# First raw version of the fused post-LN kernel: five hand-synchronised engine programs, a two-tile software pipeline, top-k threshold search, ternary FFN and three layer norms

A Trainium2 kernel in raw Bass, reviewed for correctness before it was run.

## The reference

~~~python
import numpy as np
import jax
import jax.numpy as jnp
def _softmax(x, axis=-1):
    return jax.nn.softmax(x, axis=axis)
def _gelu(x):
    return jax.nn.gelu(x, approximate=True)
def _silu(x):
    return jax.nn.silu(x)
def _sigmoid(x):
    return jax.nn.sigmoid(x)
def _layernorm(x, axis=-1, eps=1e-05):
    m = jnp.mean(x, axis=axis, keepdims=True)
    v = jnp.var(x, axis=axis, keepdims=True)
    return (x - m) / jnp.sqrt(v + eps)
def _scatter_add(tgt, idx, src, axis=0):
    return tgt.at[idx].add(src)
def _segment_sum(src, seg, n):
    return jax.ops.segment_sum(src, seg, n)
kernel_name = 'mk_seq_postln_d1_jaxref_r4_28171b'
def setup_inputs(seed: int=0):
    np.random.seed(seed)
    _w = jnp.asarray
    def _L0_attn_setup():
        import jax, jax.numpy as jnp
        import numpy as np
        ETA = 0.01
        ALPHA = 0.95
        THRESHOLD = 1.0
        B, S, IN, OUT = (4, 512, 512, 512)
        def _reference_tuple_inner(x, W, target_W, delta_W):
            y = jnp.einsum('bsi,oi->bso', x, W + delta_W)
            predicted = jnp.einsum('bsi,oi->bso', x, target_W)
            teach = y - predicted
            surprise = jnp.mean(jnp.linalg.norm(teach, axis=-1))
            denom = jnp.float32(B * S)
            delta = jnp.einsum('bso,bsi->oi', teach, x) / denom
            new_delta_W = jnp.where(surprise > THRESHOLD, ALPHA * delta_W + ETA * delta, delta_W)
            return (y, new_delta_W)
        key = jax.random.key(seed)
        k1, k2, k3, k4 = jax.random.split(key, 4)
        bound = 1.0 / np.sqrt(IN)
        x = jax.random.normal(k1, (B, S, IN), dtype=jnp.float32)
        W = jax.random.uniform(k2, (OUT, IN), jnp.float32, -bound, bound)
        target_W = jax.random.uniform(k3, (OUT, IN), jnp.float32, -bound, bound)
        delta_W = 0.01 * jax.random.normal(k4, (OUT, IN), dtype=jnp.float32)
        return {'x': x, 'W': W, 'target_W': target_W, 'delta_W': delta_W}
    _L0_attn_in = _L0_attn_setup()
    def _L0_ffn_setup():
        import jax, jax.numpy as jnp
        import numpy as np
        TARGET_SPARSITY = 0.9
        LN_EPS = 1e-05
        def ternary_quant(W):
            scale = jnp.mean(jnp.abs(W))
            q = jnp.clip(jnp.round(W / (scale + 1e-08)), -1.0, 1.0) * scale
            return W + jax.lax.stop_gradient(q - W)
        def layernorm(x, gamma, beta):
            mu = jnp.mean(x, axis=-1, keepdims=True)
            var = jnp.var(x, axis=-1, keepdims=True)
            return (x - mu) * jax.lax.rsqrt(var + LN_EPS) * gamma + beta
        key = jax.random.key(seed)
        ks = jax.random.split(key, 3)
        B, S, D, N = (4, 512, 512, 2048)
        x = jax.random.normal(ks[0], (B, S, D), dtype=jnp.float32)
        W_syn = jax.random.normal(ks[1], (N, D), dtype=jnp.float32) * (1.0 / np.sqrt(D))
        b_syn = jnp.zeros((N,), dtype=jnp.float32)
        W_out = jax.random.normal(ks[2], (D, N), dtype=jnp.float32) * (1.0 / np.sqrt(N))
        b_out = jnp.zeros((D,), dtype=jnp.float32)
        gamma = jnp.ones((D,), dtype=jnp.float32)
        beta = jnp.zeros((D,), dtype=jnp.float32)
        return {'x': x, 'W_syn': W_syn, 'b_syn': b_syn, 'W_out': W_out, 'b_out': b_out, 'gamma': gamma, 'beta': beta}
    _L0_ffn_in = _L0_ffn_setup()
    _d = {'L0_attn_x': _L0_attn_in['x'], 'L0_attn_W': _L0_attn_in['W'], 'L0_attn_target_W': _L0_attn_in['target_W'], 'L0_attn_delta_W': _L0_attn_in['delta_W'], 'L0_ffn_W_syn': _L0_ffn_in['W_syn'], 'L0_ffn_b_syn': _L0_ffn_in['b_syn'], 'L0_ffn_W_out': _L0_ffn_in['W_out'], 'L0_ffn_b_out': _L0_ffn_in['b_out'], 'L0_ffn_gamma': _L0_ffn_in['gamma'], 'L0_ffn_beta': _L0_ffn_in['beta']}
    _x0 = _d['L0_attn_x']
    _d['L0_attn_x'] = jax.random.normal(jax.random.fold_in(jax.random.key(seed), 1), (8, 512, 512), dtype=_x0.dtype)
    del _x0
    return _d
def reference(L0_attn_x, L0_attn_W, L0_attn_target_W, L0_attn_delta_W, L0_ffn_W_syn, L0_ffn_b_syn, L0_ffn_W_out, L0_ffn_b_out, L0_ffn_gamma, L0_ffn_beta):
    def _L0_attn_ref(x, W, target_W, delta_W):
        import jax, jax.numpy as jnp
        import numpy as np
        ETA = 0.01
        ALPHA = 0.95
        THRESHOLD = 1.0
        B, S, IN, OUT = (4, 512, 512, 512)
        def _reference_tuple_inner(x, W, target_W, delta_W):
            y = jnp.einsum('bsi,oi->bso', x, W + delta_W)
            predicted = jnp.einsum('bsi,oi->bso', x, target_W)
            teach = y - predicted
            surprise = jnp.mean(jnp.linalg.norm(teach, axis=-1))
            denom = jnp.float32(B * S)
            delta = jnp.einsum('bso,bsi->oi', teach, x) / denom
            new_delta_W = jnp.where(surprise > THRESHOLD, ALPHA * delta_W + ETA * delta, delta_W)
            return (y, new_delta_W)
        return _reference_tuple_inner(x, W, target_W, delta_W)[0]
    def _L0_ffn_ref(x, W_syn, b_syn, W_out, b_out, gamma, beta):
        import jax, jax.numpy as jnp
        import numpy as np
        TARGET_SPARSITY = 0.9
        LN_EPS = 1e-05
        def ternary_quant(W):
            scale = jnp.mean(jnp.abs(W))
            q = jnp.clip(jnp.round(W / (scale + 1e-08)), -1.0, 1.0) * scale
            return W + jax.lax.stop_gradient(q - W)
        def layernorm(x, gamma, beta):
            mu = jnp.mean(x, axis=-1, keepdims=True)
            var = jnp.var(x, axis=-1, keepdims=True)
            return (x - mu) * jax.lax.rsqrt(var + LN_EPS) * gamma + beta
        B, S, D = x.shape
        N = W_syn.shape[0]
        x_flat = x.reshape(-1, D)
        z = x_flat @ ternary_quant(W_syn).T + b_syn
        k = max(1, int(N * (1.0 - TARGET_SPARSITY)))
        topv, _ = jax.lax.top_k(z, k)
        thresh = topv[:, -1:]
        hidden = jnp.where(z >= thresh, jax.nn.relu(z), 0.0)
        out = hidden @ ternary_quant(W_out).T + b_out
        out = out.reshape(B, S, D)
        return layernorm(x + out, gamma, beta)
    x = L0_attn_x
    x = _layernorm(x + _L0_attn_ref(x, L0_attn_W, L0_attn_target_W, L0_attn_delta_W), axis=-1)
    x = _layernorm(x + _L0_ffn_ref(x, L0_ffn_W_syn, L0_ffn_b_syn, L0_ffn_W_out, L0_ffn_b_out, L0_ffn_gamma, L0_ffn_beta), axis=-1)
    return x
_drawn_inputs = setup_inputs
def setup_inputs(seed=0):
    import zlib
    import numpy as np
    out = dict(_drawn_inputs(seed))
    spreads = {'L0_ffn_b_syn': (0.0, 0.1),
     'L0_ffn_b_out': (0.0, 0.1),
     'L0_ffn_gamma': (1.0, 0.2),
     'L0_ffn_beta': (0.0, 0.1)}
    factors = {}
    for name, (base, spread) in spreads.items():
        noise = np.random.default_rng([zlib.crc32(name.encode()), seed]).standard_normal(out[name].shape)
        drawn = base * np.exp(spread * noise) if base else spread * noise
        out[name] = jnp.asarray(drawn.astype(out[name].dtype))
    for name, factor in factors.items():
        out[name] = (out[name] * factor).astype(out[name].dtype)
    return out
~~~

## The kernel

A first version; none has passed the check yet.

The kernel processes 4096 tokens as 16 pairs of 128-row tiles and spreads each pair over several windows, so that the first matmul and layer norm, the threshold search, the selection, and the output matmul with the last two norms overlap across engines. The 204th-largest activation is found by five sign-count rounds shared by ScalarE and GpSimd, then a max-8 pick, with an exact fallback when the pick misses. Activations are split into fp16 high and low parts against ternary fp16 weights, so that matmuls stay fast and accurate. Every cross-engine dependency is an explicit counting semaphore, and the steady windows run in a hardware loop.

~~~python
import concourse.bass as bass
from concourse import mybir
from contextlib import ExitStack
FP32 = mybir.dt.float32
FP16 = mybir.dt.float16
I32 = mybir.dt.int32
ALU = mybir.AluOpType
ACT = mybir.ActivationFunctionType
P = 128
TOK, D, N = 4096, 512, 2048
TILES = TOK // P
PAIRS = TILES // 2
KD = D // P
KN = N // P
QB = 4
NQ = KN // QB
BANK = 512
HALF = N // 2
TOPK = max(1, int(N * (1.0 - 0.9)))
LN_EPS = 1e-5
X_SCALE = 512.0
H_LIMIT = 16384.0
ROUNDS = 5
SPREAD = 1.27
MIDDLE = TOPK - 4.5
SIGN_MID = 2 * MIDDLE - N
SLOPE = 0.9 / (2 * N * 0.1755)
DAMP = 0.4
T_MIN = 1e-18
LOWEST = -3.0e38
def postln_kernel(nc, x, xT, wT, dwT, w_synT, b_syn, w_outT, b_out, gamma, beta, out):
    ctx = ExitStack()
    with ctx:
        def sb(name, shape, dt=FP32):
            return ctx.enter_context(nc.sbuf_tensor(name, shape, dt))
        def pb(name, shape, dt=FP32):
            return ctx.enter_context(nc.psum_tensor(name, shape, dt))
        def sem(name):
            return ctx.enter_context(nc.semaphore(name))
        def sem2(name):
            return [sem(f"{name}{j}") for j in range(2)]
        ZS, XS = 3, 4
        zring = sb("zring", [P, ZS * 2 * N])
        w_sb = sb("w_sb", [P, N])
        h_sb = sb("h_sb", [P, 2 * N])
        junk = sb("junk", [P, N], FP16)
        t_syn = sb("t_syn", [P, KD, N], FP16)
        t_out = sb("t_out", [P, KN, D], FP16)
        weff = sb("weff", [P, KD, D])
        bias_z = sb("bias_z", [P, N])
        bout_bc = sb("bout_bc", [P, D])
        gamma_bc = sb("gamma_bc", [P, D])
        beta_bc = sb("beta_bc", [P, D])
        xT_sb = sb("xT_sb", [P, KD, 2 * P])
        x_sb = sb("x_sb", [P, 2, D])
        u_sb = sb("u_sb", [P, 2, D])
        x1_sb = sb("x1_sb", [P, 2, D])
        x1b = sb("x1b", [P, XS * 2 * D])
        x1g = sb("x1g", [P, XS * 2 * D])
        x1hi = sb("x1hi", [P, 2, KD, P], FP16)
        x1lo = sb("x1lo", [P, 2, KD, P], FP16)
        hhi = sb("hhi", [P, NQ, QB, P], FP16)
        hlo = sb("hlo", [P, NQ, QB, P], FP16)
        r_sb = sb("r_sb", [P, 2, D])
        v_sb = sb("v_sb", [P, 2, D])
        y_sb = sb("y_sb", [P, 2, D])
        ident = sb("ident", [P, P])
        ones = sb("ones", [P, P])
        place = sb("place", [P, 8])
        cst = sb("cst", [P, 2])
        st1, st2, st3 = (sb(f"st{k}", [P, 2, 6]) for k in (1, 2, 3))
        mv1, mv2, mv3 = (sb(f"mv{k}", [P, 2, 2]) for k in (1, 2, 3))
        rs1, rs2, rs3 = (sb(f"rs{k}", [P, 2, 2]) for k in (1, 2, 3))
        zsum = sb("zsum", [P, 2, 2])
        zsq = sb("zsq", [P, 2])
        tq = sb("tq", [P, 2, 8])
        negt = sb("negt", [P, 2])
        ngh = sb("ngh", [P, 2])
        dev = sb("dev", [P, 2, 2])
        signs = sb("signs", [P, 2])
        signs_fin = sb("signs_fin", [P, 2])
        t_fin = sb("t_fin", [P, 2])
        m8 = sb("m8", [P, 2, 8])
        pick = sb("pick", [P, 2, 8])
        hit = sb("hit", [P, 2])
        ok = sb("ok", [P, 2])
        thr = sb("thr", [P, 2])
        flag = sb("flag", [1, 2], I32)
        psyn = sb("psyn", [P, KD])
        pout = sb("pout", [P, 4])
        part = sb("part", [P, 2])
        sc = sb("sc", [P, 12])
        z_ps = pb("z_ps", [P, 2, HALF])
        tr_ps = [pb(f"tr_ps{k}", [P, BANK]) for k in range(2)]
        u_ps = pb("u_ps", [P, BANK])
        o_ps = pb("o_ps", [P, BANK])
        neg = x1b[:, 3 * 2 * D:3 * 2 * D + N // 2].bitcast(FP16)
        syn_in = [zring[:, k * N:(k + 1) * N] for k in range(KD)]
        out_in = [zring[:, (KD + k) * N:(KD + k + 1) * N] for k in range(2)] + \
                 [h_sb[:, k * N:(k + 1) * N] for k in range(2)]
        dw_in = w_sb[:, 0:KD * D].rearrange("p (k n) -> p k n", k=KD)
        x_loaded = sem("x_loaded")
        weff_loaded = sem("weff_loaded")
        syn_loaded = [sem(f"syn_loaded{k}") for k in range(KD)]
        out_loaded = [sem(f"out_loaded{k}") for k in range(4)]
        vec_loaded = sem("vec_loaded")
        bsyn_loaded = sem("bsyn_loaded")
        stored = sem("stored")
        consts_made = sem("consts_made")
        weff_made = sem("weff_made")
        abs_summed = sem("abs_summed")
        part_summed = sem("part_summed")
        sums_ready = sem("sums_ready")
        t_syn_made = sem("t_syn_made")
        t_out_made = sem("t_out_made")
        setup_step = sem("setup_step")
        pool_setup = sem("pool_setup")
        u_ready = sem("u_ready")
        u_read = sem("u_read")
        u_done = sem("u_done")
        ln1_bn = sem("ln1_bn")
        ln1_stats = sem("ln1_stats")
        ln1_rstd = sem("ln1_rstd")
        x1_ready = sem("x1_ready")
        x1_adds = sem("x1_adds")
        x1T_ready = sem("x1T_ready")
        x_hi = sem("x_hi")
        x_lo = sem("x_lo")
        z_ready = sem("z_ready")
        z_evac = sem("z_evac")
        squared = sem("squared")
        t_ready = sem2("t_ready")
        t_step = sem2("t_step")
        counted = sem2("counted")
        masked = sem("masked")
        max8_done = sem("max8_done")
        picked = sem("picked")
        hit_done = sem("hit_done")
        selected = sem("selected")
        flag_ready = sem("flag_ready")
        flag_read = sem("flag_read")
        fb_step = sem("fb_step")
        h_ready = sem("h_ready")
        hT_ready = sem("hT_ready")
        h_hi = sem("h_hi")
        h_lo = sem("h_lo")
        m3_done = sem("m3_done")
        o_read = sem("o_read")
        ln2_bn = sem("ln2_bn")
        ln2_stats = sem("ln2_stats")
        ln2_rstd = sem("ln2_rstd")
        centred = sem("centred")
        v_done = sem("v_done")
        ln3_bn = sem("ln3_bn")
        ln3_stats = sem("ln3_stats")
        ln3_rstd = sem("ln3_rstd")
        y_ready = sem("y_ready")
        eps_step = [sem(f"eps_step{k}") for k in range(3)]
        def wait(eng, s, value):
            if isinstance(value, int) and value <= 0:
                return
            eng.wait_ge(s, value)
        def wait_apart(eng, s, value):
            if not isinstance(value, int):
                eng.wait_ge(consts_made, 1)
            wait(eng, s, value)
        def zslot(pair, j):
            return (pair % ZS) * (2 * N) + j * N
        def xslot(pair, j):
            return (pair % XS) * (2 * D) + j * D
        def windows(eng, body, ahead=1):
            def stages(i):
                return (0 <= i + ahead < PAIRS, 0 <= i < PAIRS, 0 <= i - 1 < PAIRS, 0 <= i - 2 < PAIRS)
            full = [i for i in range(-1, PAIRS + 2) if all(stages(i))][1:]
            for i in range(-1, full[0]):
                body(i, *stages(i))
            with eng.Fori(full[0], full[-1] + 1) as i:
                body(i, True, True, True, True)
            for i in range(full[-1] + 1, PAIRS + 2):
                body(i, *stages(i))
        block = ctx.enter_context(nc.Block())
        @block.sync
        def _(sp):
            xT_v = xT.rearrange("(k p) t -> p k t", p=P)
            x_v = x.rearrange("(t p) d -> p t d", p=P)
            out_v = out.rearrange("(t p) d -> p t d", p=P)
            syn_v = w_synT.rearrange("(k p) n -> p k n", p=P)
            outw_v = w_outT.rearrange("(k p) d -> p k d", p=P)
            for k in range(KD):
                sp.dma_start(syn_in[k], syn_v[:, k, :]).then_inc(syn_loaded[k], 16)
            sp.dma_start(weff[:, :, :], wT.rearrange("(k p) n -> p k n", p=P)).then_inc(weff_loaded, 16)
            sp.dma_start(dw_in, dwT.rearrange("(k p) n -> p k n", p=P)).then_inc(weff_loaded, 16)
            def load(pair):
                wait(sp, x_loaded, 32 * pair)
                wait(sp, u_ready, 2 * pair)
                wait_apart(sp, u_read, 2 * pair)
                sp.dma_start(xT_sb[:, :, :], xT_v[:, :, bass.ds(pair * (2 * P), 2 * P)]).then_inc(x_loaded, 16)
                sp.dma_start(x_sb[:, :, :], x_v[:, bass.ds(pair * 2, 2), :]).then_inc(x_loaded, 16)
            load(0)
            sp.dma_start(bias_z[:, :], b_syn.rearrange("(a n) -> a n", a=1).broadcast_to([P, N])).then_inc(bsyn_loaded, 16)
            for k in range(4):
                dst = out_in[k].rearrange("p (c d) -> p c d", d=D)
                sp.dma_start(dst, outw_v[:, QB * k:QB * (k + 1), :]).then_inc(out_loaded[k], 16)
            for dst, src in ((bout_bc, b_out), (gamma_bc, gamma), (beta_bc, beta)):
                sp.dma_start(dst[:, :], src.rearrange("(a n) -> a n", a=1).broadcast_to([P, D])).then_inc(vec_loaded, 16)
            def body(i, A, B, S, Dd):
                if A:
                    load(i + 2)
                if Dd:
                    for j in range(2):
                        t = 2 * (i - 2) + j
                        wait(sp, y_ready, t + 1)
                        wait_apart(sp, stored, 16 * t)
                        sp.dma_start(out_v[:, t, :] if isinstance(t, int) else out_v[:, bass.ds(t, 1), :],
                                     y_sb[:, j, :] if isinstance(t, int) else y_sb[:, j:j + 1, :]).then_inc(stored, 16)
            windows(sp, body, ahead=2)
            sp.wait_ge(stored, 16 * TILES)
        @block.gpsimd
        def _(pool):
            g = nc.gpsimd
            g.memset(ident[:, :], 0.0).then_inc(pool_setup, 1)
            g.memset(ones[:, :], 1.0).then_inc(pool_setup, 1)
            g.memset(cst[:, 0:1], -0.5).then_inc(pool_setup, 1)
            g.memset(cst[:, 1:2], 0.5).then_inc(pool_setup, 1)
            for k in range(8):
                g.memset(place[:, k:k + 1], float(2 * (TOPK - 1 - k) - N)).then_inc(pool_setup, 1)
            pool.wait_ge(pool_setup, 12)
            g.affine_select(out=ident[:, :], in_=ident[:, :], compare_op=ALU.not_equal, fill=1.0, base=0,
                            pattern=[[-1, P]], channel_multiplier=1).then_inc(consts_made, 1)
            pool.wait_ge(consts_made, 1)
            def rstd(k, t, j, stats, mv, rs, done):
                wait_apart(pool, stats, t + 1)
                g.tensor_scalar(rs[:, j, 1:2], mv[:, j, 1:2], LN_EPS, None, ALU.add).then_inc(eps_step[k], 1)
                pool.wait_ge(eps_step[k], t + 1)
                g.tensor_tensor(rs[:, j, 0:1], rs[:, j, 1:2], cst[:, 0:1], ALU.pow).then_inc(done, 1)
            def first(pair, j):
                t = 2 * pair + j
                q = lambda c: tq[:, j, c:c + 1]
                wait_apart(pool, squared, t + 1)
                link(j, pair, g.tensor_tensor(q(0), zsum[:, j, 0:1], zsum[:, j, 1:2], ALU.add))
                link(j, pair, g.tensor_scalar(q(1), q(0), 1.0 / N, None, ALU.mult))
                link(j, pair, g.tensor_tensor(q(2), q(1), q(1), ALU.mult))
                link(j, pair, g.tensor_scalar(q(3), zsq[:, j:j + 1], 1.0 / N, q(2), ALU.mult, ALU.subtract))
                link(j, pair, g.tensor_scalar(q(4), q(3), 0.0, None, ALU.max))
                link(j, pair, g.tensor_tensor(q(5), q(4), cst[:, 1:2], ALU.pow))
                link(j, pair, g.tensor_scalar(q(6), q(5), SPREAD, q(1), ALU.mult, ALU.add))
                link(j, pair, g.tensor_scalar(ngh[:, j:j + 1], q(5), -SLOPE, None, ALU.mult))
                link(j, pair, g.tensor_scalar(dev[:, j, 0:1], q(5), 0.0, None, ALU.mult))
                g.tensor_scalar(negt[:, j:j + 1], q(6), -1.0, -T_MIN, ALU.mult, ALU.min).then_inc(t_ready[j], 1)
            def update(pair, j, r):
                q = lambda c: tq[:, j, c:c + 1]
                new, old = dev[:, j, r % 2:r % 2 + 1], dev[:, j, (r + 1) % 2:(r + 1) % 2 + 1]
                wait_apart(pool, counted[j], ROUNDS * pair + r)
                link(j, pair, g.tensor_scalar(new, signs[:, j:j + 1], -SIGN_MID, None, ALU.add))
                if r > 1:
                    link(j, pair, g.tensor_tensor(q(0), new, old, ALU.mult))
                    link(j, pair, g.tensor_scalar(q(1), q(0), 0.0, -DAMP, ALU.is_lt, ALU.mult))
                    link(j, pair, g.tensor_scalar(ngh[:, j:j + 1], q(1), 1.0, ngh[:, j:j + 1], ALU.add, ALU.mult))
                link(j, pair, g.tensor_tensor(q(2), new, new, ALU.mult))
                link(j, pair, g.tensor_scalar(q(3), q(2), 8.5 ** 2, ngh[:, j:j + 1], ALU.is_gt, ALU.mult))
                link(j, pair, g.tensor_scalar(q(4), new, q(3), negt[:, j:j + 1], ALU.mult, ALU.add))
                if r < ROUNDS - 1:
                    g.tensor_scalar(negt[:, j:j + 1], q(4), -T_MIN, None, ALU.min).then_inc(t_ready[j], 1)
                else:
                    link(j, pair, g.tensor_scalar(negt[:, j:j + 1], q(4), -T_MIN, None, ALU.min))
                    wait_apart(pool, selected, 2 * pair + j - 1)
                    g.tensor_scalar(t_fin[:, j:j + 1], negt[:, j:j + 1], -1.0, None, ALU.mult).then_inc(t_ready[j], 1)
            LINKS = 9 + 4 + 7 * (ROUNDS - 2) + 1
            nth = [0, 0]
            def link(j, pair, ins):
                nth[j] += 1
                ins.then_inc(t_step[j], 1)
                wait_apart(pool, t_step[j], LINKS * pair + nth[j])
            def adds(i, j):
                t = 2 * (i + 1) + j
                wait_apart(pool, x1_ready, t + 1)
                if isinstance(i, int) and i == -1 and j == 0:
                    pool.wait_ge(vec_loaded, 48)
                g.tensor_tensor(x1b[:, bass.ds(xslot(i + 1, j), D)], x1_sb[:, j, :], bout_bc[:, :], ALU.add)
                g.tensor_tensor(x1g[:, bass.ds(xslot(i + 1, j), D)], x1_sb[:, j, :], beta_bc[:, :], ALU.add)\
                    .then_inc(x1_adds, 1)
            def body(i, A, B, S, Dd):
                nth[0] = nth[1] = 0
                a, d = 2 * (i + 1), 2 * (i - 2)
                if B:
                    first(i, 0)
                    first(i, 1)
                if A:
                    rstd(0, a, 0, ln1_stats, mv1, rs1, ln1_rstd)
                if B:
                    update(i, 0, 1)
                    update(i, 1, 1)
                if A:
                    rstd(0, a + 1, 1, ln1_stats, mv1, rs1, ln1_rstd)
                    adds(i, 0)
                if B:
                    update(i, 0, 2)
                if A:
                    adds(i, 1)
                if B:
                    update(i, 1, 2)
                if Dd:
                    rstd(1, d, 0, ln2_stats, mv2, rs2, ln2_rstd)
                if B:
                    update(i, 0, 3)
                if Dd:
                    rstd(2, d, 0, ln3_stats, mv3, rs3, ln3_rstd)
                if B:
                    update(i, 1, 3)
                    update(i, 0, 4)
                    update(i, 1, 4)
                if Dd:
                    rstd(1, d + 1, 1, ln2_stats, mv2, rs2, ln2_rstd)
                    rstd(2, d + 1, 1, ln3_stats, mv3, rs3, ln3_rstd)
            windows(pool, body)
        @block.scalar
        def _(act):
            for k in range(KD):
                act.wait_ge(syn_loaded[k], 16)
                nc.scalar.activation(junk[:, :], syn_in[k], ACT.Abs, accum_out=psyn[:, k:k + 1]).then_inc(abs_summed, 1)
            def square(pair, j):
                t = 2 * pair + j
                wait_apart(act, z_evac, 2 * t + 2)
                nc.scalar.activation(junk[:, :], zring[:, bass.ds(zslot(pair, j), N)], ACT.Square,
                                     accum_out=zsq[:, j:j + 1]).then_inc(squared, 1)
            def count(pair, j, r):
                wait_apart(act, t_ready[j], ROUNDS * pair + r + 1)
                dst = signs if r < ROUNDS - 1 else signs_fin
                nc.scalar.activation(junk[:, :], zring[:, bass.ds(zslot(pair, j), N)], ACT.Sign,
                                     bias=negt[:, j:j + 1], accum_out=dst[:, j:j + 1]).then_inc(counted[j], 1)
            def hi_x(t, j):
                wait(act, x1T_ready, t + 1)
                wait(act, z_ready, 2 * t - 2)
                nc.scalar.activation(x1hi[:, j, :, :], tr_ps[0][:, :].rearrange("p (k t) -> p k t", k=KD), ACT.Copy,
                                     scale=X_SCALE).then_inc(x_hi, 1)
            def hi_h(t, q):
                wait(act, hT_ready, 4 * t + q + 1)
                wait(act, m3_done, 4 * t + q - 3)
                nc.scalar.activation(hhi[:, q, :, :], tr_ps[q % 2][:, :].rearrange("p (k t) -> p k t", k=QB),
                                     ACT.Copy).then_inc(h_hi, 1)
            def body(i, A, B, S, Dd):
                def c(j, r):
                    if B:
                        count(i, j, r)
                if B:
                    square(i, 0)
                    square(i, 1)
                c(0, 0)
                c(1, 0)
                c(0, 1)
                for j, between in ((0, ((1, 1), (0, 2), (1, 2))), (1, ((0, 4), (1, 4), None))):
                    a, d = 2 * (i + 1) + j, 2 * (i - 2) + j
                    if Dd:
                        hi_h(d, 0)
                        hi_h(d, 1)
                    if between[0]:
                        c(*between[0])
                    if Dd:
                        hi_h(d, 2)
                    if between[1]:
                        c(*between[1])
                    if Dd:
                        hi_h(d, 3)
                    if A:
                        hi_x(a, j)
                    if between[2]:
                        c(*between[2])
                    if j == 0:
                        c(0, 3)
                        c(1, 3)
                if isinstance(i, int) and i == -1:
                    for k in range(4):
                        act.wait_ge(out_loaded[k], 16)
                        nc.scalar.activation(junk[:, :], out_in[k], ACT.Abs, accum_out=pout[:, k:k + 1])\
                            .then_inc(abs_summed, 1)
            windows(act, body)
        @block.vector
        def _(dve):
            v = nc.vector
            nstep = [0]
            def link(ins):
                nstep[0] += 1
                ins.then_inc(setup_step, 1)
                dve.wait_ge(setup_step, nstep[0])
            dve.wait_ge(weff_loaded, 32)
            v.tensor_tensor(weff[:, :, :], weff[:, :, :], dw_in, ALU.add).then_inc(weff_made, 1)
            dve.wait_ge(abs_summed, KD)
            v.tensor_reduce(part[:, 0:1], psyn[:, :], mybir.AxisListType.X, ALU.add).then_inc(part_summed, 1)
            dve.wait_ge(sums_ready, 1)
            link(v.tensor_scalar(sc[:, 0:1], u_ps[:, 0:1], 1.0 / (N * D), None, ALU.mult))
            link(v.tensor_scalar(sc[:, 1:2], sc[:, 0:1], 1e-8, 0.5, ALU.add, ALU.mult))
            link(v.tensor_scalar(sc[:, 2:3], sc[:, 1:2], -1.0, None, ALU.mult))
            def ternary(dst, src, hi, lo, done):
                link(v.tensor_scalar(neg[:, :], src, lo, None, ALU.is_lt))
                v.scalar_tensor_tensor(dst, src, hi, neg[:, :], ALU.is_gt, ALU.subtract).then_inc(done, 1)
            for k in range(KD):
                ternary(t_syn[:, k, :], syn_in[k], sc[:, 1:2], sc[:, 2:3], t_syn_made)
            dve.wait_ge(bsyn_loaded, 16)
            link(v.tensor_reduce(sc[:, 3:4], bias_z[:, :], mybir.AxisListType.X, ALU.max))
            link(v.tensor_scalar(sc[:, 3:4], sc[:, 3:4], 0.0, None, ALU.max))
            link(v.scalar_tensor_tensor(sc[:, 4:5], sc[:, 0:1], float(D), sc[:, 3:4], ALU.mult, ALU.add))
            link(v.tensor_scalar(sc[:, 4:5], sc[:, 4:5], 1e-20, None, ALU.max))
            link(v.tensor_scalar(sc[:, 5:6].bitcast(I32), sc[:, 4:5].bitcast(I32), 0x7F800000, None, ALU.bitwise_and))
            link(v.reciprocal(sc[:, 6:7], sc[:, 5:6]))
            link(v.tensor_scalar(sc[:, 6:7], sc[:, 6:7], H_LIMIT, None, ALU.mult))
            link(v.tensor_scalar(bias_z[:, :], bias_z[:, :], sc[:, 6:7], None, ALU.mult))
            link(v.tensor_scalar(sc[:, 7:8], sc[:, 0:1], sc[:, 6:7], 1.0 / X_SCALE, ALU.mult, ALU.mult))
            def out_weights():
                dve.wait_ge(abs_summed, KD + 4)
                v.tensor_reduce(part[:, 1:2], pout[:, :], mybir.AxisListType.X, ALU.add).then_inc(part_summed, 1)
                dve.wait_ge(sums_ready, 2)
                link(v.tensor_scalar(sc[:, 8:9], o_ps[:, 0:1], 1.0 / (N * D), None, ALU.mult))
                link(v.tensor_scalar(sc[:, 9:10], sc[:, 8:9], 1e-8, 0.5, ALU.add, ALU.mult))
                link(v.tensor_scalar(sc[:, 10:11], sc[:, 9:10], -1.0, None, ALU.mult))
                link(v.tensor_scalar(sc[:, 11:12], sc[:, 5:6], sc[:, 8:9], 1.0 / H_LIMIT, ALU.mult, ALU.mult))
                for k in range(4):
                    ternary(t_out[:, QB * k:QB * (k + 1), :].rearrange("p c d -> p (c d)"), out_in[k],
                            sc[:, 9:10], sc[:, 10:11], t_out_made)
            def bn(st, mv, src, step, done, t, j):
                v.bn_stats(st[:, j, :], src).then_inc(step, 1)
                wait_apart(dve, step, t + 1)
                v.bn_aggr(mv[:, j, :], st[:, j, :]).then_inc(done, 1)
            def ln1_in(i, j):
                t = 2 * (i + 1) + j
                dve.wait_ge(x_loaded, 32 * (i + 2))
                dve.wait_ge(u_ready, t + 1)
                v.tensor_tensor(u_sb[:, j, :], u_ps[:, :], x_sb[:, j, :], ALU.add).then_inc(u_read, 1)
                dve.wait_ge(u_read, t + 1)
                bn(st1, mv1, u_sb[:, j, :], ln1_bn, ln1_stats, t, j)
            def ln1_out(i, j):
                t = 2 * (i + 1) + j
                dve.wait_ge(ln1_rstd, t + 1)
                wait(dve, x1T_ready, t - 1)
                wait(dve, x1_adds, t - 1)
                v.tensor_scalar(x1_sb[:, j, :], u_sb[:, j, :], mv1[:, j, 0:1], rs1[:, j, 0:1],
                                ALU.subtract, ALU.mult).then_inc(x1_ready, 1)
            def lo_x(i, j):
                t = 2 * (i + 1) + j
                dve.wait_ge(x_hi, t + 1)
                wait(dve, z_ready, 2 * t - 2)
                v.scalar_tensor_tensor(x1lo[:, j, :, :].rearrange("p k t -> p (k t)"), tr_ps[0][:, :], X_SCALE,
                                       x1hi[:, j, :, :].rearrange("p k t -> p (k t)"),
                                       ALU.mult, ALU.subtract).then_inc(x_lo, 1)
            def evac(i, j, c):
                t = 2 * (i + 1) + j
                dve.wait_ge(z_ready, 2 * t + c + 1)
                if c == 0:
                    wait(dve, t_ready[j], ROUNDS * i + 1)
                v.scalar_tensor_tensor(zring[:, bass.ds(zslot(i + 1, j) + c * HALF, HALF)], z_ps[:, c, :],
                                       sc[:, 7:8], bias_z[:, c * HALF:(c + 1) * HALF], ALU.mult, ALU.add,
                                       accum_out=zsum[:, j, c:c + 1]).then_inc(z_evac, 1)
            def below(i, j):
                p, t = i - 1, 2 * (i - 1) + j
                dve.wait_ge(counted[j], ROUNDS * (p + 1))
                v.scalar_tensor_tensor(w_sb[:, :], zring[:, bass.ds(zslot(p + ZS, j), N)], t_fin[:, j:j + 1],
                                       zring[:, bass.ds(zslot(p + ZS, j), N)], ALU.is_le, ALU.mult).then_inc(masked, 1)
                wait_apart(dve, masked, t + 1)
            def select(i, j):
                p, t = i - 1, 2 * (i - 1) + j
                v.max(out=m8[:, j, :], in_=w_sb[:, :]).then_inc(max8_done, 1)
                dve.wait_ge(max8_done, t + 1)
                v.scalar_tensor_tensor(pick[:, j, :], place[:, :], signs_fin[:, j:j + 1], m8[:, j, :],
                                       ALU.is_equal, ALU.mult, accum_out=thr[:, j:j + 1]).then_inc(picked, 1)
                dve.wait_ge(picked, t + 1)
                v.tensor_scalar(pick[:, j, :], place[:, :], signs_fin[:, j:j + 1], 0.0, ALU.is_equal, ALU.add,
                                accum_out=hit[:, j:j + 1]).then_inc(hit_done, 1)
                dve.wait_ge(hit_done, t + 1)
                if j == 0:
                    wait(dve, flag_ready, p)
                v.scalar_tensor_tensor(ok[:, j:j + 1], m8[:, j, 0:1], t_fin[:, j:j + 1], hit[:, j:j + 1],
                                       ALU.is_lt, ALU.mult).then_inc(selected, 1)
            def general(i):
                p = i - 1
                dve.wait_ge(flag_ready, p + 1)
                v.tensor_copy(flag[:, :], u_ps[0:1, 0:2]).then_inc(flag_read, 1)
                wait_apart(dve, flag_read, p + 1)
                for j in range(2):
                    good = dve.value_load(flag[0:1, j:j + 1], min_val=0, max_val=P)
                    with dve.If(good != P):
                        v.tensor_copy(w_sb[:, :], zring[:, bass.ds(zslot(p + ZS, j), N)])
                        dve.drain()
                        full, last = divmod(TOPK - 1, 8)
                        with dve.Fori(0, full):
                            v.max(out=m8[:, j, :], in_=w_sb[:, :])
                            dve.drain()
                            v.match_replace(out=w_sb[:, :], in_to_replace=m8[:, j, :], in_values=w_sb[:, :],
                                            imm_value=LOWEST)
                            dve.drain()
                        v.max(out=m8[:, j, :], in_=w_sb[:, :])
                        dve.drain()
                        v.tensor_scalar(thr[:, j:j + 1], m8[:, j, last:last + 1], 0.0, None, ALU.max)
                        dve.drain()
            def hidden(i, j):
                p, t = i - 1, 2 * (i - 1) + j
                wait(dve, hT_ready, 4 * t - 4)
                v.scalar_tensor_tensor(h_sb[:, j * N:(j + 1) * N], zring[:, bass.ds(zslot(p + ZS, j), N)],
                                       thr[:, j:j + 1], zring[:, bass.ds(zslot(p + ZS, j), N)],
                                       ALU.is_ge, ALU.mult).then_inc(h_ready, 1)
            def lo_h(i, j, q):
                t = 2 * (i - 2) + j
                dve.wait_ge(h_hi, 4 * t + q + 1)
                wait(dve, m3_done, 4 * t + q - 3)
                v.tensor_tensor(hlo[:, q, :, :].rearrange("p k t -> p (k t)"), tr_ps[q % 2][:, :],
                                hhi[:, q, :, :].rearrange("p k t -> p (k t)"), ALU.subtract).then_inc(h_lo, 1)
            def ln2_in(i, j):
                t = 2 * (i - 2) + j
                dve.wait_ge(m3_done, 4 * t + 4)
                wait(dve, x1_adds, t + 1)
                v.scalar_tensor_tensor(r_sb[:, j, :], o_ps[:, :], sc[:, 11:12],
                                       x1b[:, bass.ds(xslot(i - 2 + XS, j), D)], ALU.mult, ALU.add).then_inc(o_read, 1)
                dve.wait_ge(o_read, t + 1)
                bn(st2, mv2, r_sb[:, j, :], ln2_bn, ln2_stats, t, j)
            def ln3_in(i, j):
                t = 2 * (i - 2) + j
                dve.wait_ge(ln2_stats, t + 1)
                v.scalar_tensor_tensor(v_sb[:, j, :], r_sb[:, j, :], mv2[:, j, 0:1], gamma_bc[:, :],
                                       ALU.subtract, ALU.mult).then_inc(centred, 1)
                dve.wait_ge(centred, t + 1)
                dve.wait_ge(ln2_rstd, t + 1)
                v.scalar_tensor_tensor(v_sb[:, j, :], v_sb[:, j, :], rs2[:, j, 0:1],
                                       x1g[:, bass.ds(xslot(i - 2 + XS, j), D)], ALU.mult, ALU.add).then_inc(v_done, 1)
                dve.wait_ge(v_done, t + 1)
                bn(st3, mv3, v_sb[:, j, :], ln3_bn, ln3_stats, t, j)
            def ln3_out(i, j):
                t = 2 * (i - 2) + j
                dve.wait_ge(ln3_rstd, t + 1)
                wait(dve, stored, 16 * (t - 1))
                v.tensor_scalar(y_sb[:, j, :], v_sb[:, j, :], mv3[:, j, 0:1], rs3[:, j, 0:1],
                                ALU.subtract, ALU.mult).then_inc(y_ready, 1)
            def body(i, A, B, S, Dd):
                if isinstance(i, int) and i == -1:
                    pass
                if S:
                    below(i, 0)
                    select(i, 0)
                if A:
                    ln1_in(i, 0)
                if Dd:
                    lo_h(i, 0, 0)
                if A:
                    ln1_in(i, 1)
                if Dd:
                    lo_h(i, 0, 1)
                if A:
                    ln1_out(i, 0)
                if Dd:
                    lo_h(i, 0, 2)
                if A:
                    ln1_out(i, 1)
                if Dd:
                    lo_h(i, 0, 3)
                if A:
                    lo_x(i, 0)
                if S:
                    below(i, 1)
                if Dd:
                    ln2_in(i, 0)
                if A:
                    evac(i, 0, 0)
                if S:
                    select(i, 1)
                if A:
                    evac(i, 0, 1)
                if Dd:
                    lo_h(i, 1, 0)
                    ln3_in(i, 0)
                    lo_h(i, 1, 1)
                    lo_h(i, 1, 2)
                    ln3_out(i, 0)
                    lo_h(i, 1, 3)
                if A:
                    lo_x(i, 1)
                if S:
                    general(i)
                    hidden(i, 0)
                if A:
                    evac(i, 1, 0)
                if Dd:
                    ln2_in(i, 1)
                if S:
                    hidden(i, 1)
                if Dd:
                    ln3_in(i, 1)
                if A:
                    evac(i, 1, 1)
                if Dd:
                    ln3_out(i, 1)
                if isinstance(i, int) and i == -1:
                    out_weights()
            windows(dve, body)
        @block.tensor
        def _(pe):
            mm = nc.tensor.matmul
            def mm1(i, j):
                t = 2 * (i + 1) + j
                pe.wait_ge(x_loaded, 32 * (i + 2))
                wait(pe, u_read, t)
                if j == 0:
                    wait(pe, flag_read, i - 1)
                for k in range(KD):
                    last = mm(u_ps[:, :], xT_sb[:, k, j * P:(j + 1) * P], weff[:, k, :], start=k == 0, stop=k == KD - 1)
                last.then_inc(u_ready, 1)
            def t1(i, j, Dd):
                t = 2 * (i + 1) + j
                pe.wait_ge(x1_ready, t + 1)
                if Dd:
                    wait(pe, h_lo, 4 * (2 * (i - 2) + j) + 3)
                else:
                    wait(pe, x_lo, t)
                for k in range(KD):
                    last = nc.tensor.transpose(tr_ps[0][:, k * P:(k + 1) * P], x1_sb[:, j, k * P:(k + 1) * P], ident[:, :])
                last.then_inc(x1T_ready, 1)
            def mm2(i, j):
                t = 2 * (i + 1) + j
                pe.wait_ge(x_lo, t + 1)
                for c in range(2):
                    wait(pe, z_evac, 2 * t + c - 1)
                    for k in range(KD):
                        for src in (x1hi, x1lo):
                            for b in range(HALF // BANK):
                                n0 = c * HALF + b * BANK
                                last = mm(z_ps[:, c, b * BANK:(b + 1) * BANK], src[:, j, k, :],
                                          t_syn[:, k, n0:n0 + BANK],
                                          start=k == 0 and src is x1hi, stop=k == KD - 1 and src is x1lo)
                    last.then_inc(z_ready, 1)
            def t2(i, j, q, A):
                t = 2 * (i - 2) + j
                if q == 0:
                    pe.wait_ge(h_ready, t + 1)
                    wait(pe, x_lo, 2 * (i + 1) + j if A else TILES)
                elif q == 1:
                    wait(pe, h_lo, 4 * t)
                else:
                    pe.wait_ge(h_lo, 4 * t + q - 1)
                for b in range(QB):
                    c0 = j * N + (QB * q + b) * P
                    last = nc.tensor.transpose(tr_ps[q % 2][:, b * P:(b + 1) * P], h_sb[:, c0:c0 + P], ident[:, :])
                last.then_inc(hT_ready, 1)
            def mm3(i, j, q):
                t = 2 * (i - 2) + j
                pe.wait_ge(h_lo, 4 * t + q + 1)
                if q == 0:
                    wait(pe, o_read, t)
                for b in range(QB):
                    for src in (hhi, hlo):
                        last = mm(o_ps[:, :], src[:, q, b, :], t_out[:, QB * q + b, :],
                                  start=q == 0 and b == 0 and src is hhi,
                                  stop=q == NQ - 1 and b == QB - 1 and src is hlo)
                last.then_inc(m3_done, 1)
            pe.wait_ge(consts_made, 1)
            pe.wait_ge(part_summed, 1)
            mm(u_ps[:, 0:1], ones[:, :], part[:, 0:1], start=True, stop=True).then_inc(sums_ready, 1)
            def body(i, A, B, S, Dd):
                if isinstance(i, int) and i == -1:
                    pe.wait_ge(weff_made, 1)
                    pe.wait_ge(setup_step, 1)
                if A:
                    mm1(i, 0)
                    mm1(i, 1)
                for j in range(2):
                    if Dd:
                        t2(i, j, 0, A)
                        t2(i, j, 1, A)
                        if isinstance(i, int) and i == 2 and j == 0:
                            pe.wait_ge(t_out_made, 4)
                        mm3(i, j, 0)
                        t2(i, j, 2, A)
                        mm3(i, j, 1)
                        t2(i, j, 3, A)
                        mm3(i, j, 2)
                    if A:
                        t1(i, j, Dd)
                    if Dd:
                        mm3(i, j, 3)
                    if A:
                        if isinstance(i, int) and i == -1 and j == 0:
                            pe.wait_ge(t_syn_made, KD)
                        mm2(i, j)
                    if S and j == 0:
                        wait(pe, selected, 2 * (i - 1) + 2)
                        wait(pe, u_read, 2 * (i + 1) + 2 if A else TILES)
                        mm(u_ps[0:1, 0:2], ones[:, 0:1], ok[:, :], start=True, stop=True).then_inc(flag_ready, 1)
                if isinstance(i, int) and i == -1:
                    pe.wait_ge(part_summed, 2)
                    mm(o_ps[:, 0:1], ones[:, :], part[:, 1:2], start=True, stop=True).then_inc(sums_ready, 1)
                    pe.wait_ge(t_out_made, 4)
            windows(pe, body)
_INS = ["x", "xT", "wT", "dwT", "w_synT", "b_syn", "w_outT", "b_out", "gamma", "beta"]
def kernel(L0_attn_x, L0_attn_W, L0_attn_target_W, L0_attn_delta_W, L0_ffn_W_syn, L0_ffn_b_syn, L0_ffn_W_out,
           L0_ffn_b_out, L0_ffn_gamma, L0_ffn_beta):
    import numpy as np
    import concourse.bacc as bacc
    from concourse.bass_utils import run_bass_kernel_spmd
    x = np.asarray(L0_attn_x)
    shape = x.shape
    x = x.reshape(TOK, D)
    host = {"x": x, "xT": x.T, "wT": np.asarray(L0_attn_W).T, "dwT": np.asarray(L0_attn_delta_W).T,
            "w_synT": np.asarray(L0_ffn_W_syn).T, "b_syn": np.asarray(L0_ffn_b_syn),
            "w_outT": np.asarray(L0_ffn_W_out).T, "b_out": np.asarray(L0_ffn_b_out),
            "gamma": np.asarray(L0_ffn_gamma), "beta": np.asarray(L0_ffn_beta)}
    nc = bacc.Bacc("TRN2", target_bir_lowering=False, num_devices=1)
    arrays, args = {}, []
    for name in _INS:
        a = np.ascontiguousarray(host[name])
        arrays[f"in_{name}"] = a
        args.append(nc.dram_tensor(f"in_{name}", a.shape, mybir.dt.from_np(a.dtype), kind="ExternalInput").ap())
    args.append(nc.dram_tensor("out_y", (TOK, D), FP32, kind="ExternalOutput").ap())
    postln_kernel(nc, *args)
    r = run_bass_kernel_spmd(nc, [arrays], core_ids=[0])
    return r.results[0]["out_y"].reshape(shape)
~~~

## The check

The check is the build for the chip, then a run in the instruction-level simulator with its race detector on. The run must end, and the outputs must be finite and agree with the reference within bounds. The ways it can end:

A. it passes
B. a data race: two accesses to the same memory (SBUF, PSUM or DRAM) that nothing orders, a PSUM bank conflict among them
C. a semaphore race: a wait that different increments can meet, or an increment or clear that is not ordered with a wait and can change what the wait sees
D. deadlock or hang: instructions wait on each other for ever, whether the build finds the cycle, the simulator stops, or the run times out
E. NaN or inf turns up in an output or on the way
F. wrong values: finite, but they differ from the reference by more than the check allows
G. a read of memory that was never written or still holds another tile's data, or an access out of bounds
H. the build refuses the kernel: no space, an operand or instruction that the hardware rules do not allow, or a check of the builder such as low-precision accumulation
I. the chip stops the program with an error

## The review, before the run

**Cross-engine order within one window (least trusted).** All five programs are hand-interleaved, and each engine blocks at its waits in program order. The first window with B and Dd both true is i = 2, which is unrolled, so its numbers are exact. Here d = 0.

- Pool runs `update(i, 0, 3)`, then `rstd(2, d, 0, ln3_stats, mv3, rs3, ln3_rstd)`, then `update(i, 1, 3)`. The `rstd` waits for `ln3_stats` >= 1. Only `ln3_in` on the vector engine raises that semaphore.
- The vector engine runs `lo_h(i, 1, 0)` immediately before `ln3_in(i, 0)`. With t = 1, that `lo_h` executes `dve.wait_ge(h_hi, 4 * t + q + 1)`, so it needs `h_hi` >= 5. Tile 0 supplies four increments. The fifth is `hi_h(1, 0)` on ScalarE.
- ScalarE reaches `hi_h(1, 0)` only in the j = 1 trip. The j = 0 trip ends with `c(0, 3)` and `c(1, 3)`. `c(1, 3)` waits for `t_ready[1]` >= 5*2+3+1 = 14.
- `t_ready[1]` has 10 from pairs 0 and 1, then 11 from `first`, 12 from round 1 and 13 from round 2. The 14th comes from `update(2, 1, 3)`, which sits behind the blocked `rstd` on Pool.

The ring is therefore Pool → vector → ScalarE → Pool. No other instruction raises any of the three semaphores. The Trainium skill's PSUM page says the ScalarE, VectorE and GpSimdE queues are strict FIFO, so nothing can overtake. Nothing in windows -1, 0 or 1 meets this, because Dd is false there.

**Other waits in the window.** `update(1, 4)` waits for `selected` 2i, given by `select(i, 1)` after `evac(i, 0, 0)`; that chain does not loop. The flag matmul needs both selects and precedes `t2(i, 1, 0)`; `select(i, 1)` comes before `lo_h(i, 1, 0)`, so that is sound. Setup also resolves: `out_weights` follows the four Abs passes at i = -1.

**Counts.**
- `LINKS` = 9+4+21+1 = 35 matches the calls to `link`.
- `t_ready` and `counted` each rise by 5 per pair.
- `pool_setup` reaches 12.
- `x_loaded` and `stored` are serialised by SP's own waits.
- Apart from DMA completions, each semaphore has one incrementing engine.

**PSUM.**
- z_ps (four banks), two tr_ps, u_ps and o_ps fill exactly eight banks.
- `mm2` waits for `z_evac` 2t+c-1, the previous read of that half.
- `lo_x` and `lo_h` wait for ScalarE's high-part read, so the two engines do not read one bank together.
- `t1` waits for `h_lo` 4t+3 before reusing `tr_ps[0]`.
- The flag matmul waits for `u_read`, and the next `mm1` waits for `flag_read`.

**SBUF reuse.**
- Large tensors total about 208,000 bytes per partition and small ones under 1 KB. The Trainium skill's SBUF page gives about 208 KiB usable, so it fits narrowly.
- The zring slot for pair i+1 was last read by `hidden` of pair i-2, one window earlier.
- x1b/x1g slots are four deep, and `x1_ready` orders their reuse.
- `h_sb` reuse waits for `hT_ready` 4t-4.
- `y_sb` reuse waits for `stored` 16(t-1).
- Staging in zring, `h_sb`, `w_sb` and `neg` is consumed before it is overwritten.

**Numerics.** The scale makes z about 1024 times its true value, so its spread is near 700. `Square` into fp16 `junk` therefore exceeds 65504. `junk` is never read and the sum goes to fp32 `zsq`, so results are unaffected, but a simulator strict about infinities would object in window 0, before the ring forms. The hi/lo split and the fallback look sound.

**Build.** The integer immediate in `bitwise_and`, `pow` on Pool, and register modulo in `zslot` are small doubts.

Chances: A 2%, B 2%, C 1%, D 85%, E 5%, F 1%, G 1%, H 3%, I 0%.

Forecast: D.

## The result

The version failed with a data race.

~~~text
RaceCondition: Single-core race (core 0)
WRITE(junk) without proper synchronization with prior op WRITE(junk) which is Activation instruction #1, but this WRITE is only synchronized with Activation instructions through #0.
Prior Instruction I-1375 : ACT Activation wait:S[syn_loaded0]>=16 out=[dt.float16@junk_set:[[2048, 128], [1, 2048]], dt.float32@psyn_set:[[4, 128], [1, 1]]] in=[dt.float32@zring_set:[[12288, 128], [1, 2048]], 0, 1, 0] func=ActivationFunctionType.Abs  update:S[abs_summed]++1
Current Instruction I-1377 : ACT Activation wait:S[syn_loaded1]>=16 out=[dt.float16@junk_set:[[2048, 128], [1, 2048]], dt.float32@psyn_set+1:[[4, 128], [1, 1]]] in=[dt.float32@zring_set+2048:[[12288, 128], [1, 2048]], 0, 1, 0] func=ActivationFunctionType.Abs  update:S[abs_summed]++1
~~~

## The repair

A later version passed the same check. Against the failing version:

~~~diff
--- before.py
+++ after.py
@@ -43,7 +43,7 @@
         zring = sb("zring", [P, ZS * 2 * N])
         w_sb = sb("w_sb", [P, N])
         h_sb = sb("h_sb", [P, 2 * N])
-        junk = sb("junk", [P, N], FP16)
+        junk = sb("junk", [P, 2, N], FP16)
         t_syn = sb("t_syn", [P, KD, N], FP16)
         t_out = sb("t_out", [P, KN, D], FP16)
         weff = sb("weff", [P, KD, D])
@@ -62,7 +62,6 @@
         hhi = sb("hhi", [P, NQ, QB, P], FP16)
         hlo = sb("hlo", [P, NQ, QB, P], FP16)
         r_sb = sb("r_sb", [P, 2, D])
-        v_sb = sb("v_sb", [P, 2, D])
         y_sb = sb("y_sb", [P, 2, D])
         ident = sb("ident", [P, P])
         ones = sb("ones", [P, P])
@@ -155,15 +154,16 @@
         ln3_stats = sem("ln3_stats")
         ln3_rstd = sem("ln3_rstd")
         y_ready = sem("y_ready")
+        apart = sem("apart")
         eps_step = [sem(f"eps_step{k}") for k in range(3)]
         def wait(eng, s, value):
             if isinstance(value, int) and value <= 0:
                 return
             eng.wait_ge(s, value)
         def wait_apart(eng, s, value):
+            wait(eng, s, value)
             if not isinstance(value, int):
-                eng.wait_ge(consts_made, 1)
-            wait(eng, s, value)
+                eng.sem_inc(apart, 1)
         def zslot(pair, j):
             return (pair % ZS) * (2 * N) + j * N
         def xslot(pair, j):
@@ -191,8 +191,8 @@
             sp.dma_start(weff[:, :, :], wT.rearrange("(k p) n -> p k n", p=P)).then_inc(weff_loaded, 16)
             sp.dma_start(dw_in, dwT.rearrange("(k p) n -> p k n", p=P)).then_inc(weff_loaded, 16)
             def load(pair):
-                wait(sp, x_loaded, 32 * pair)
-                wait(sp, u_ready, 2 * pair)
+                wait_apart(sp, x_loaded, 32 * pair)
+                wait_apart(sp, u_ready, 2 * pair)
                 wait_apart(sp, u_read, 2 * pair)
                 sp.dma_start(xT_sb[:, :, :], xT_v[:, :, bass.ds(pair * (2 * P), 2 * P)]).then_inc(x_loaded, 16)
                 sp.dma_start(x_sb[:, :, :], x_v[:, bass.ds(pair * 2, 2), :]).then_inc(x_loaded, 16)
@@ -209,7 +209,7 @@
                 if Dd:
                     for j in range(2):
                         t = 2 * (i - 2) + j
-                        wait(sp, y_ready, t + 1)
+                        wait_apart(sp, y_ready, t + 1)
                         wait_apart(sp, stored, 16 * t)
                         sp.dma_start(out_v[:, t, :] if isinstance(t, int) else out_v[:, bass.ds(t, 1), :],
                                      y_sb[:, j, :] if isinstance(t, int) else y_sb[:, j:j + 1, :]).then_inc(stored, 16)
@@ -303,10 +303,10 @@
                     rstd(1, d, 0, ln2_stats, mv2, rs2, ln2_rstd)
                 if B:
                     update(i, 0, 3)
+                    update(i, 1, 3)
                 if Dd:
                     rstd(2, d, 0, ln3_stats, mv3, rs3, ln3_rstd)
                 if B:
-                    update(i, 1, 3)
                     update(i, 0, 4)
                     update(i, 1, 4)
                 if Dd:
@@ -317,16 +317,20 @@
         def _(act):
             for k in range(KD):
                 act.wait_ge(syn_loaded[k], 16)
-                nc.scalar.activation(junk[:, :], syn_in[k], ACT.Abs, accum_out=psyn[:, k:k + 1]).then_inc(abs_summed, 1)
+                wait(act, abs_summed, k - 1)
+                nc.scalar.activation(junk[:, k % 2, :], syn_in[k], ACT.Abs, accum_out=psyn[:, k:k + 1]).then_inc(abs_summed, 1)
             def square(pair, j):
                 t = 2 * pair + j
                 wait_apart(act, z_evac, 2 * t + 2)
-                nc.scalar.activation(junk[:, :], zring[:, bass.ds(zslot(pair, j), N)], ACT.Square,
+                if isinstance(pair, int) and pair == 0:
+                    act.wait_ge(abs_summed, KD + 4)
+                wait_apart(act, counted[j], ROUNDS * pair)
+                nc.scalar.activation(junk[:, j, :], zring[:, bass.ds(zslot(pair, j), N)], ACT.Square,
                                      accum_out=zsq[:, j:j + 1]).then_inc(squared, 1)
             def count(pair, j, r):
                 wait_apart(act, t_ready[j], ROUNDS * pair + r + 1)
                 dst = signs if r < ROUNDS - 1 else signs_fin
-                nc.scalar.activation(junk[:, :], zring[:, bass.ds(zslot(pair, j), N)], ACT.Sign,
+                nc.scalar.activation(junk[:, j, :], zring[:, bass.ds(zslot(pair, j), N)], ACT.Sign,
                                      bias=negt[:, j:j + 1], accum_out=dst[:, j:j + 1]).then_inc(counted[j], 1)
             def hi_x(t, j):
                 wait(act, x1T_ready, t + 1)
@@ -371,7 +375,8 @@
                 if isinstance(i, int) and i == -1:
                     for k in range(4):
                         act.wait_ge(out_loaded[k], 16)
-                        nc.scalar.activation(junk[:, :], out_in[k], ACT.Abs, accum_out=pout[:, k:k + 1])\
+                        act.wait_ge(abs_summed, KD + k - 1)
+                        nc.scalar.activation(junk[:, k % 2, :], out_in[k], ACT.Abs, accum_out=pout[:, k:k + 1])\
                             .then_inc(abs_summed, 1)
             windows(act, body)
         @block.vector
@@ -390,11 +395,12 @@
             link(v.tensor_scalar(sc[:, 0:1], u_ps[:, 0:1], 1.0 / (N * D), None, ALU.mult))
             link(v.tensor_scalar(sc[:, 1:2], sc[:, 0:1], 1e-8, 0.5, ALU.add, ALU.mult))
             link(v.tensor_scalar(sc[:, 2:3], sc[:, 1:2], -1.0, None, ALU.mult))
-            def ternary(dst, src, hi, lo, done):
+            def ternary(dst, src, hi, lo, done, k):
+                wait(dve, done, k)
                 link(v.tensor_scalar(neg[:, :], src, lo, None, ALU.is_lt))
                 v.scalar_tensor_tensor(dst, src, hi, neg[:, :], ALU.is_gt, ALU.subtract).then_inc(done, 1)
             for k in range(KD):
-                ternary(t_syn[:, k, :], syn_in[k], sc[:, 1:2], sc[:, 2:3], t_syn_made)
+                ternary(t_syn[:, k, :], syn_in[k], sc[:, 1:2], sc[:, 2:3], t_syn_made, k)
             dve.wait_ge(bsyn_loaded, 16)
             link(v.tensor_reduce(sc[:, 3:4], bias_z[:, :], mybir.AxisListType.X, ALU.max))
             link(v.tensor_scalar(sc[:, 3:4], sc[:, 3:4], 0.0, None, ALU.max))
@@ -415,7 +421,7 @@
                 link(v.tensor_scalar(sc[:, 11:12], sc[:, 5:6], sc[:, 8:9], 1.0 / H_LIMIT, ALU.mult, ALU.mult))
                 for k in range(4):
                     ternary(t_out[:, QB * k:QB * (k + 1), :].rearrange("p c d -> p (c d)"), out_in[k],
-                            sc[:, 9:10], sc[:, 10:11], t_out_made)
+                            sc[:, 9:10], sc[:, 10:11], t_out_made, k)
             def bn(st, mv, src, step, done, t, j):
                 v.bn_stats(st[:, j, :], src).then_inc(step, 1)
                 wait_apart(dve, step, t + 1)
@@ -446,6 +452,7 @@
                 dve.wait_ge(z_ready, 2 * t + c + 1)
                 if c == 0:
                     wait(dve, t_ready[j], ROUNDS * i + 1)
+                    wait(dve, h_ready, t - 2 * ZS + 1)
                 v.scalar_tensor_tensor(zring[:, bass.ds(zslot(i + 1, j) + c * HALF, HALF)], z_ps[:, c, :],
                                        sc[:, 7:8], bias_z[:, c * HALF:(c + 1) * HALF], ALU.mult, ALU.add,
                                        accum_out=zsum[:, j, c:c + 1]).then_inc(z_evac, 1)
@@ -513,19 +520,19 @@
             def ln3_in(i, j):
                 t = 2 * (i - 2) + j
                 dve.wait_ge(ln2_stats, t + 1)
-                v.scalar_tensor_tensor(v_sb[:, j, :], r_sb[:, j, :], mv2[:, j, 0:1], gamma_bc[:, :],
+                v.scalar_tensor_tensor(r_sb[:, j, :], r_sb[:, j, :], mv2[:, j, 0:1], gamma_bc[:, :],
                                        ALU.subtract, ALU.mult).then_inc(centred, 1)
                 dve.wait_ge(centred, t + 1)
                 dve.wait_ge(ln2_rstd, t + 1)
-                v.scalar_tensor_tensor(v_sb[:, j, :], v_sb[:, j, :], rs2[:, j, 0:1],
+                v.scalar_tensor_tensor(r_sb[:, j, :], r_sb[:, j, :], rs2[:, j, 0:1],
                                        x1g[:, bass.ds(xslot(i - 2 + XS, j), D)], ALU.mult, ALU.add).then_inc(v_done, 1)
                 dve.wait_ge(v_done, t + 1)
-                bn(st3, mv3, v_sb[:, j, :], ln3_bn, ln3_stats, t, j)
+                bn(st3, mv3, r_sb[:, j, :], ln3_bn, ln3_stats, t, j)
             def ln3_out(i, j):
                 t = 2 * (i - 2) + j
                 dve.wait_ge(ln3_rstd, t + 1)
                 wait(dve, stored, 16 * (t - 1))
-                v.tensor_scalar(y_sb[:, j, :], v_sb[:, j, :], mv3[:, j, 0:1], rs3[:, j, 0:1],
+                v.tensor_scalar(y_sb[:, j, :], r_sb[:, j, :], mv3[:, j, 0:1], rs3[:, j, 0:1],
                                 ALU.subtract, ALU.mult).then_inc(y_ready, 1)
             def body(i, A, B, S, Dd):
                 if isinstance(i, int) and i == -1:
~~~

## Which parts matter

Each of these was run through the same check:

- the repair without its part at lines 164 to 212 (from `if not isinstance(value, int):`) of the failing version: passed the check
- only the part of the repair at lines 306 to 320 (from `if Dd:`) of the failing version: was refused by the build ("IndexError: too many indices for AP: access pattern is 2-dimensional, but 3 were indexed /   line 709, in kernel: postln_kernel(nc, *args) /   line 316, in postln_kernel: @block.scalar")
- only the part of the repair at lines 324 to 374 (from `nc.scalar.activation(junk[:, :], zring[:, bass.ds(zslot(pair, j), N)],`) of the failing version: was refused by the build ("IndexError: too many indices for AP: access pattern is 2-dimensional, but 3 were indexed /   line 316, in postln_kernel: @block.scalar /   line 380, in _: windows(act, body)")
- the repair without its part at lines 306 to 320 (from `if Dd:`) of the failing version: was refused by the build ("AssertionError: activation free size mismatch: AP[0] has 4096 elements per partition, AP[1] has 2048 elements per partition /   line 714, in kernel: postln_kernel(nc, *args) /   line 316, in postln_kernel: @block.scalar")
- the repair without its part at lines 324 to 374 (from `nc.scalar.activation(junk[:, :], zring[:, bass.ds(zslot(pair, j), N)],`) of the failing version: was refused by the build ("AssertionError: activation free size mismatch: AP[0] has 4096 elements per partition, AP[1] has 2048 elements per partition /   line 316, in postln_kernel: @block.scalar /   line 377, in _: windows(act, body)")
- the repair without its part at lines 393 to 418 (from `def ternary(dst, src, hi, lo, done):`) of the failing version: failed with a data race ("RaceCondition: Single-core race (core 0) / WRITE(x1b) without proper synchronization with prior op READ(x1b) which is DVE instruction #7, but this WRITE is only synchronized with DVE instructions through #6. / Prior Instruction I-1802 : DVE TensorScalarPtr wait:S[setup_step]>=4 out=[dt.float16@t_syn_set:[[8192, 128], [1, 2048]]] in=[dt.float32@zring_set:[[12288, 128], [1, 2048]], dt.float32@sc_set+1:[[12, 128], [1, 1]], dt.float16@x1b_set+6144:[[8192, 128], [1, 2048]]] op0=AluOpType.is_gt reverse0=False op1=AluOpType.subtract reverse1=False apply_transpo")

## Why

**The fault.** `junk = sb("junk", [P, N], FP16)` is one scratch buffer, and every accumulating ScalarE pass writes its elementwise result there. Only the `accum_out` sums are wanted. The first two writers are the k = 0 and k = 1 trips of the setup loop:

`act.wait_ge(syn_loaded[k], 16)`
`nc.scalar.activation(junk[:, :], syn_in[k], ACT.Abs, accum_out=psyn[:, k:k + 1])`

The message fits those trips. I-1375 waits on `syn_loaded0`, reads `zring_set` and sums into `psyn_set`. I-1377 waits on `syn_loaded1`, reads `zring_set+2048` and sums into `psyn_set+1`. Both write the same `junk` range.

The second trip's only wait is on a DMA semaphore, which says nothing about the first activation having completed. `abs_summed` would say so, but ScalarE never waits on it. The checker therefore credits the second write with Activation instructions "through #0" while the prior write is #1. Issue order on one engine does not count as ordering here.

By the code, the same gap recurs later. `square(i, 0)` and `square(i, 1)` wait on `z_evac` and, in the loop, on `consts_made`; neither covers the previous write of `junk`. The first `count` of tile 0 needs `squared` for tile 0, so tile 1's square may still be writing `junk`.

**What removes it.** `junk` becomes `[P, 2, N]` and the writes of each slot are ordered:
- Setup uses slot `k % 2` with `wait(act, abs_summed, k - 1)`. Trip 2 thus waits for trip 0, and trip 3 for trip 1.
- The later Abs loop waits for `KD + k - 1`, so its first two trips wait for counts 3 and 4.
- `square` waits for `KD + 4` at pair 0 and for `counted[j]` >= `ROUNDS * pair`.
- `count` needs no new wait. `t_ready[j]` already follows the same tile's square or previous count.

These waits order the writes, so they cure the race rather than silence the check.

**What the runs decide.**
- Omitting lines 393 to 418 fails with a second race. `neg` aliases `x1b` from fp32 offset 3072, printed as `x1b_set+6144` in fp16. DVE instruction #7 counts out as the k = 0 `scalar_tensor_tensor`: weight add, reduce, three `sc` links, `neg`, then this one. The overwriting instruction is cut from the message. In code order it is the next `ternary`'s write of `neg`. `wait(dve, done, k)` orders it.
- Omitting lines 164 to 212 passes, so the `wait_apart` and SP changes are not needed to pass this check.
- The four runs on lines 306 to 320 and 324 to 374 were refused by the build, because `junk`'s new shape and its indexing were split. They show that the `junk` edits belong together, not which wait matters.

**Not settled.** Lines 306 to 320 also move `update(i, 1, 3)` ahead of the `ln3_stats` wait on Pool. By the code, the old order closes a ring at window 2, but no run isolates it. Dropping `v_sb` frees 4096 bytes per partition, exactly what `junk` gained; whether the space was needed is not run. The extra `h_ready` wait in `evac` has no run of its own. In window 2 the earlier `h_hi` waits already follow the reads it protects.

## On a chip

The `junk` race should do no visible harm: no line reads `junk`, and the two sums go to different columns of `psyn`, which rests on the code. The `neg` race touches live data, but no measurement shown settles whether the chip lets the second instruction overwrite it early. The Trainium skill's VectorE page measures stale reads for unsynchronised same-engine read-after-write, not for this write-after-read order.

## The review in hindsight

The review forecast D and gave B 2%. It did look at `junk`, but only for its values: "`junk` is never read and the sum goes to fp32 `zsq`, so results are unaffected". A race check needs no reader; two unordered writes are enough. Listing the writers of `junk` with the wait before each would have shown only `syn_loaded[k]` between the first two, both using `junk[:, :]`.

It also wrote "Staging in zring, `h_sb`, `w_sb` and `neg` is consumed before it is overwritten." For `neg` that assumed program order on the vector engine. In `ternary`, the second instruction raises `done`, and nothing on that engine waits for it before the next trip rewrites `neg`. The run without lines 393 to 418 fails on exactly that. The code's many waits on its own engine's semaphores, such as `wait_apart(dve, masked, t + 1)`, hinted that program order was not enough.

The deadlock ring holds by the code: `ln3_stats` >= 1, `h_hi` >= 5 and `t_ready[1]` >= 14 close it, and the repair moves the call that the ring turns on. It lies in window 2, however, while the race is at the second activation of setup. No run shows the hang.

## What to carry to other kernels

In hand-synchronised code, list every writer of each scratch buffer, including outputs nobody reads, and find the wait that proves the previous writer or reader complete. Program order on one engine did not satisfy this check, for write after write on ScalarE or for write after read on the vector engine. Look first at setup loops that reuse one temporary: a wait on an input's DMA that was issued without waiting for the previous trip says nothing about that trip's instruction. When several faults are in view, place each in time, because a run that stops at its first fault reports that one.
